# A change to a kernel

A Trainium2 kernel in raw Bass. Each change is traced through the code before it is run; then its result is given, and at the end why.

## The inputs

The reference program's inputs, by name, type and shape:

~~~text
x: float32 [4, 256, 128]
ctx_1024: float32 [4, 1601, 128]
mask_Bx1xSxS2_ff0: float32 [4, 1, 256, 1601]
L0_xattn_Wq: float32 [128, 128]
L0_xattn_bq: float32 [128]
L0_xattn_Wk: float32 [128, 128]
L0_xattn_bk: float32 [128]
L0_xattn_Wv: float32 [128, 128]
L0_xattn_bv: float32 [128]
L0_xattn_Wo: float32 [128, 128]
L0_xattn_bo: float32 [128]
L0_ffn_Wp: float32 [128, 128]
L0_ffn_sim_matrix: float32 [8, 128]
L0_ffn_temperature: float32 []
L0_ffn_W1: float32 [8, 128, 512]
L0_ffn_b1: float32 [8, 512]
L0_ffn_W2: float32 [8, 512, 128]
L0_ffn_b2: float32 [8, 128]
~~~

## The kernel

This version passes the check below. Parts that the changes do not touch are left out, as marked.

~~~python
from contextlib import ExitStack
import concourse.bass as bass
from concourse import mybir
ALU = mybir.AluOpType
ACT = mybir.ActivationFunctionType
AX_X = mybir.AxisListType.X
F32 = mybir.dt.float32
BF16 = mybir.dt.bfloat16
U32 = mybir.dt.uint32
P = 128
LN_EPS = 1e-5
L2_EPS = 1e-12
MASK_SCALE = -1e9
PARTS = 3
TERMS = [(0, 0), (0, 1), (0, 2), (1, 0), (1, 1), (2, 0)]
LAG = 2
def layer(nc, x, ctx_kv, mask, Wq, bq, Wk, bk, Wv, bv, Wo, bo, Wp, sim, temp, W1, b1, W2, b2, out):
    B, S, D = x.shape
    KV = ctx_kv.shape[1]
    E, _, F = W1.shape
    H = 16
    HD = D // H
    HG = 4
    PAIRS = H // 2
    PR = 2 * HD
    CROW = len(TERMS) * PR
    KROWS = CROW + PARTS
    NCH = -(-KV // P)
    KEYS = [min(P, KV - c * P) for c in range(NCH)]
    SLOTS = HG * NCH
    TT = S // P
    NT = B * TT
    FC = F // P
    EF = E * FC
    GW = D + E
    INV_SQRT_D = float(D) ** -0.5
    BANK = 512
    NK4 = -(-NCH // 4)
    NM2 = -(-NCH // 2)
    MB = 3
    before = [("bias", 0, 0)] + [("ctxT", 0, i) for i in range(NK4)] + [("kT", 0, i) for i in range(NK4)] + \
        [("xnT0", 0, i) for i in range(NT // 4)] + [("q", 0, i) for i in range(B * S // BANK)] + \
        [("shift", 0, 0)] + [("v", 0, i) for i in range(NK4)] + [("maskT", 0, i) for i in range(NM2)] + \
        [("simT", 0, 0), ("WpT", 0, 0), ("WpSim", 0, 0)]
    during = [(1, "v", 0, 2), (3, "v", 0, 3), (4, "oT", -1, 3), (5, "ctxT", 1, 0), (6, "onT", -1, 0),
              (7, "ctxT", 1, 1), (8, "wo", -1, 0), (9, "ctxT", 1, 2), (10, "ctxT", 1, 3), (11, "xnT", -1, 0),
              (12, "kT", 1, 0), (13, "gate", -1, 0), (14, "kT", 1, 1), (15, "kT", 1, 2), (16, "kT", 1, 3),
              (17, "combT", -1, 0), (18, "oT", 0, 0), (19, "b2", -1, 0), (24, "shift", 1, 0), (31, "oT", 0, 1),
              (40, "maskT", 1, 0), (42, "maskT", 1, 1), (43, "oT", 0, 2), (44, "maskT", 1, 2),
              (45, "v", 1, 0), (46, "maskT", 1, 3), (48, "maskT", 1, 4), (49, "v", 1, 1), (50, "maskT", 1, 5),
              (51, "maskT", 1, 6)]
    after = [("oT", B - 1, 3), ("onT", B - 1, 0), ("wo", B - 1, 0), ("xnT", B - 1, 0), ("gate", B - 1, 0),
             ("combT", B - 1, 0), ("b2", B - 1, 0)]
    BY_SCALAR = ("ctxT", "kT", "maskT", "onT")
    HALF = E // 2
    UPS = HALF * FC // 2
    DOWNS = HALF * TT
    BURST = [20, 36]
    DOWN = [21, 37]
    steps = list(before)
    at_slot = {}
    for b in range(B):
        for slot, kind, rel, part in during:
            if 0 <= b + rel < B and (kind, b + rel, part) not in before:
                at_slot[b, slot] = (len(steps), kind, b + rel, part)
                steps.append((kind, b + rel, part))
    first_after = len(steps)
    steps += after
    number = {s: n for n, s in enumerate(steps)}
    by_scalar = [sum(k in BY_SCALAR for k, _, _ in steps[:n + 1]) for n in range(len(steps))]
    by_vector = [n + 1 - by_scalar[n] for n in range(len(steps))]
    with ExitStack() as ctx:
        def sb(name, shape, dt=F32):
            return ctx.enter_context(nc.sbuf_tensor(name, shape, dt))
        def psum(name, shape):
            return ctx.enter_context(nc.psum_tensor(name, shape, F32))
        def sem(name):
            return ctx.enter_context(nc.semaphore(name))
        xs = sb("xs", [P, NT, D])
        ctx_nat = sb("ctx_nat", [P, NCH, D])
        mask_nat = sb("mask_nat", [P, MB, TT, 2 * P])
        maskT = sb("maskT", [P, NCH, S])
        ctxT = sb("ctxT", [P, KV])
        kT = sb("kT", [P, KV])
        kpart = [sb(f"kpart{i}", [P, KV], BF16) for i in range(PARTS)]
# ... lines 86 to 95 left out
        bv_all, bo_all = sb("bv_all", [P, D]), sb("bo_all", [P, D])
# ... lines 97 to 99 left out
        sim_rows = sb("sim_rows", [E, D])
        simT = sb("simT", [P, E])
        tiny = sb("tiny", [P, 16])
# ... lines 103 to 106 left out
        half = sb("half", [P, 2])
# ... lines 108 to 116 left out
        shift = sb("shift", [H, S])
# ... lines 118 to 121 left out
        onT = sb("onT", [P, S])
# ... lines 123 to 128 left out
        junk = sb("junk", [P, D])
# ... lines 130 to 143 left out
        qrest = xn1
        flat16 = flat.bitcast(BF16)
        qpart = [flat16[:, (4 + i) * B * S:(5 + i) * B * S] for i in range(PARTS)]
        w2_16 = w2[:, :, :].rearrange("p a d -> p (a d)").bitcast(BF16)
        qhalf = [w2_16[:, 2 * i * B * S:2 * (i + 1) * B * S].rearrange("p (b a s) -> p b a s", b=B, a=2)
                 for i in range(PARTS)]
# ... lines 150 to 154 left out
        def bank_of(n):
            return free[n % len(free)] if n < len(before) else misc
        def used_before(n):
            if n < len(before):
                return n - len(free) if n >= len(free) else None
            return n - 1
        x_in, w_in, ctx_in, w1_in, w2_in = (sem(n) for n in ("x_in", "w_in", "ctx_in", "w1_in", "w2_in"))
        mask_in = [sem(f"mask_in{i}") for i in range(MB)]
        k_in, q_in = sem("k_in"), sem("q_in")
        ks_in = [sem(f"ks_in{i}") for i in range(HG)]
        qs_in = [sem(f"qs_in{i}") for i in range(HG)]
        shift_in = sem("shift_in")
        out_done = sem("out_done")
        consts = sem("consts")
        pool_step = sem("pool_step")
        dve_step = sem("dve_step")
        zeroed = sem("zeroed")
        misc_full = sem("misc_full")
        act_took = sem("act_took")
        dve_took = sem("dve_took")
        scored = sem("scored")
        masked_done = sem("masked_done")
# ... lines 177 to 181 left out
        xn1_ready = sem("xn1_ready")
        kstat_done = sem("kstat_done")
        ksplit_done = sem("ksplit_done")
        qhalf_ready = sem("qhalf_ready")
# ... lines 186 to 189 left out
        sq_pool = sem("sq_pool")
# ... lines 191 to 198 left out
        sn_ready = sem("sn_ready")
        rsim_ready = sem("rsim_ready")
        block = ctx.enter_context(nc.Block())
        def rows(a, rep):
            return bass.AP(a.tensor, a.offset, [[0, rep]] + [list(d) for d in a.ap])
        @block.sync
        def _(sp):
            def load_ctx(b):
                full = (NCH - 1) * P
                if b > 0:
                    sp.wait_ge(misc_full, number["ctxT", b - 1, NK4 - 1] + 1)
                sp.dma_start(ctx_nat[:, 0:NCH - 1, :],
                             ctx_kv[b, 0:full, :].rearrange("(c p) d -> p c d", p=P)).then_inc(ctx_in, 16)
                sp.dma_start(ctx_nat[0:KEYS[-1], NCH - 1, :], ctx_kv[b, full:KV, :]).then_inc(ctx_in, 16)
            def load_mask(b, i0, i1):
                for i in range(i0, i1):
                    n = b * NM2 + i
                    if n >= MB:
                        sp.wait_ge(misc_full, number["maskT", (n - MB) // NM2, (n - MB) % NM2] + 1)
                    k0, k1 = 2 * i * P, min(2 * (i + 1) * P, KV)
                    sp.dma_start(mask_nat[:, n % MB, :, 0:k1 - k0],
                                 mask[b, 0].rearrange("(t p) k -> p t k", p=P)[:, :, k0:k1]).then_inc(mask_in[n % MB], 16)
            def stack_keys(b, hg):
                sp.wait_ge(ksplit_done, b + 1)
                if b > 0:
                    sp.wait_ge(scored, (b - 1) * SLOTS + (hg + 1) * NCH)
                for pair in (2 * hg, 2 * hg + 1):
                    for t, (kp, _) in enumerate(TERMS):
                        sp.dma_start(kstack[t * PR:(t + 1) * PR, pair, :],
                                     kpart[kp][pair * PR:(pair + 1) * PR, :]).then_inc(ks_in[hg], 16)
            def place_shift(b):
                sp.wait_ge(shift_ready, b + 1)
                for i in range(PARTS):
                    sp.dma_start(qstack[CROW + i:CROW + i + 1, b].rearrange("o p a s -> o (p a) s"),
                                 shift_part[i][:, :]).then_inc(shift_in, 16)
            load_ctx(0)
            sp.dma_start(wk[:, :], Wk).then_inc(k_in, 16)
            sp.dma_start(bias_rows[0:EF, :], b1.rearrange("e (c p) -> (e c) p", p=P)).then_inc(k_in, 16)
            sp.dma_start(bias_rows[EF:EF + 1, :], rows(bq, 1)).then_inc(k_in, 16)
            sp.dma_start(bias_rows[EF + 1:EF + 2, :], rows(bk, 1)).then_inc(k_in, 16)
            load_mask(0, 0, MB)
            stack_keys(0, 0)
            place_shift(0)
            stack_keys(0, 1)
            load_mask(0, MB, NM2)
            stack_keys(0, 2)
            stack_keys(0, 3)
            for b in range(B):
                if b == 0:
                    sp.dma_start(w1[:, :, :], W1.rearrange("e d f -> d e f")).then_inc(w1_in, 16)
                    for hg in range(HG):
                        sp.wait_ge(qs_in[hg], 16 * 2 * len(TERMS))
                    sp.dma_start(w2[:, :, :], W2.rearrange("e (c p) d -> p (e c) d", p=P)).then_inc(w2_in, 16)
                    load_ctx(1)
                if b + 1 < B:
                    stack_keys(b + 1, 0)
                    stack_keys(b + 1, 1)
                    if b + 2 < B:
                        load_ctx(b + 2)
                    place_shift(b + 1)
                    stack_keys(b + 1, 2)
                    load_mask(b + 1, 0, NM2)
                    stack_keys(b + 1, 3)
                if b > 0:
                    sp.wait_ge(result_ready, b)
                    sp.dma_start(out[b - 1].rearrange("(t p) d -> p t d", p=P),
                                 xs[:, (b - 1) * TT:b * TT, :]).then_inc(out_done, 16)
            sp.wait_ge(result_ready, B)
            sp.dma_start(out[B - 1].rearrange("(t p) d -> p t d", p=P), xs[:, (B - 1) * TT:, :]).then_inc(out_done, 16)
            sp.wait_ge(out_done, 16 * B)
        @block.gpsimd
        def _(pool):
            chain = [0]
            def link(ins):
                chain[0] += 1
                ins.then_inc(pool_step, 1)
                pool.wait_ge(pool_step, chain[0])
# ... lines 276 to 291 left out
            def split_keys(b):
                pool.wait_ge(act_took, by_scalar[number["kT", b, NK4 - 1]])
                if b > 0:
                    pool.wait_ge(ks_in[HG - 1], 16 * 2 * len(TERMS) * b)
                link(nc.gpsimd.tensor_copy(kpart[0][:, :], kT[:, :]))
                pool.wait_ge(kstat_done, b + 1)
                link(nc.gpsimd.tensor_tensor(kT[:, :], kT[:, :], kpart[0][:, :], ALU.subtract))
                link(nc.gpsimd.tensor_copy(kpart[1][:, :], kT[:, :]))
                nc.gpsimd.tensor_tensor(kpart[2][:, :], kT[:, :], kpart[1][:, :],
                                        ALU.subtract).then_inc(ksplit_done, 1)
            pool.wait_ge(qhalf_ready, 2 * PARTS)
            for hg in range(HG):
                for pair in (2 * hg, 2 * hg + 1):
                    for t, (_, qp) in enumerate(TERMS):
                        pool.dma_start(qstack[t * PR:(t + 1) * PR, :, pair],
                                       qhalf[qp][pair * PR:(pair + 1) * PR]).then_inc(qs_in[hg], 16)
            pool.wait_ge(sq_pool, 1)
            nc.gpsimd.tensor_tensor(tiny[0:E, 3:4], tiny[0:E, 2:3], minus_half[0:E, 0:1],
                                    ALU.pow).then_inc(rsim_ready, 1)
            for b in range(B + 1):
                if b > 0:
# ... lines 313 to 315 left out
                if b > 0:
                    pool.wait_ge(sq_pool, b + 1)
                    nc.gpsimd.tensor_tensor(rnorm[:, :], sumsq[:, :], minus_half[:, 0:TT],
                                            ALU.pow).then_inc(rnorm_ready, 1)
# ... lines 320 to 322 left out
        def _(pe):
            ffn_uses = [0]
            ffn_owner = []
            def ffn_bank():
                n = ffn_uses[0]
                ffn_uses[0] += 1
                if n >= 2:
                    who, count = ffn_owner[n - 2]
                    pe.wait_ge(gelu_done if who == "gelu" else down_taken, count)
                return ffn[n % 2]
            def misc_step(n, kind, b, i):
                m = used_before(n)
                if m is not None:
                    if steps[m][0] in BY_SCALAR:
                        pe.wait_ge(act_took, by_scalar[m])
                    else:
                        pe.wait_ge(dve_took, by_vector[m])
# ... lines 340 to 345 left out
                elif kind == "xnT0":
                    pe.wait_ge(xn1_ready, 4 * (i + 1))
                    for j in range(4):
                        c = 4 * i + j
# ... lines 350 to 396 left out
                elif kind == "onT":
                    pe.wait_ge(dve_took, by_vector[number["oT", b, HG - 1]])
                    for t in range(TT):
                        last = nc.tensor.transpose(misc[:, t * P:(t + 1) * P],
                                                   onat[:, t].rearrange("p h d -> p (h d)"), ident[:, :])
                elif kind == "wo":
                    pe.wait_ge(act_took, by_scalar[number["onT", b, 0]])
                    for t in range(TT):
                        last = nc.tensor.matmul(misc[:, t * D:(t + 1) * D], onT[:, t * P:(t + 1) * P], wo[:, :],
# ... lines 406 to 410 left out
                elif kind == "gate":
                    pe.wait_ge(dve_took, by_vector[number["xnT", b, 0]])
                    for t in range(TT):
                        last = nc.tensor.matmul(misc[:, t * GW:(t + 1) * GW], xn2T[:, t * P:(t + 1) * P], wg[:, :],
# ... lines 415 to 419 left out
                elif kind == "b2":
                    pe.wait_ge(dve_took, by_vector[number["combT", b, 0]])
                    for t in range(TT):
                        last = nc.tensor.matmul(misc[:, t * D:(t + 1) * D], combT[:, t * P:(t + 1) * P],
                                                b2_rows[:, :], start=True, stop=True)
                last.then_inc(misc_full, 1)
            def scores(b, hg, ch):
                g = b * SLOTS + hg * NCH + ch
                if ch == 0:
                    pe.wait_ge(ks_in[hg], 16 * 2 * len(TERMS) * (b + 1))
                    if b == 0:
                        pe.wait_ge(qs_in[hg], 16 * 2 * len(TERMS))
                    if hg == 0:
                        pe.wait_ge(shift_in, 16 * PARTS * (b + 1))
                if g >= 2:
                    pe.wait_ge(masked_done, g - 1)
                k = KEYS[ch]
                for j in range(2):
                    pair = 2 * hg + j
                    last = nc.tensor.matmul(score[g % 2][0:k, j * BANK:(j + 1) * BANK],
                                            kstack[:, pair, ch * P:ch * P + k],
                                            qstack[:, b, pair].rearrange("r a s -> r (a s)"),
                                            start=True, stop=True)
                last.then_inc(scored, 1)
            def values(g):
                b, hg, ch = g // SLOTS, g % SLOTS // NCH, g % NCH
                if ch == 0 and g > 0:
                    pe.wait_ge(pv_taken, g // NCH)
                pe.wait_ge(exp_done, g + 1)
                k = KEYS[ch]
                for j in range(4):
                    last = nc.tensor.matmul(pv[32 * j:32 * j + HD + 1, 0:S], vals[0:k, ch, 4 * hg + j, :],
                                            probs[0:k, g % 2, j * S:(j + 1) * S], start=(ch == 0),
                                            stop=(ch == NCH - 1), tile_position=(0, 32 * j))
                last.then_inc(pv_done, 1)
            def up(b, h):
                if b == 0 and h == 0:
                    pe.wait_ge(w1_in, 16)
                for i in range(0, HALF * FC, 2):
                    bank = ffn_bank()
                    for j in range(2):
                        e, c = h * HALF + (i + j) // FC, (i + j) % FC
                        last = nc.tensor.matmul(bank[:, j * S:(j + 1) * S], w1[:, e, c * P:(c + 1) * P], xn2T[:, :],
                                                start=True, stop=True)
                    last.then_inc(ffn_full, 1)
                    ffn_owner.append(("gelu", (2 * b + h) * UPS + i // 2 + 1))
            def down(b, h, u):
                e, t = u // TT, u % TT
                if u == 0:
                    pe.wait_ge(gelu_done, (2 * b + h + 1) * UPS)
                    if b == 0 and h == 0:
                        pe.wait_ge(w2_in, 16)
                bank = ffn_bank()
                for c in range(FC):
                    last = nc.tensor.matmul(bank[:, 0:D], hid[:, e * FC + c, t * P:(t + 1) * P],
                                            w2[:, (h * HALF + e) * FC + c, :], start=(c == 0), stop=(c == FC - 1))
                last.then_inc(ffn_full, 1)
                ffn_owner.append(("down", (2 * b + h) * DOWNS + u + 1))
            for n, (kind, b, i) in enumerate(before):
                misc_step(n, kind, b, i)
                pe.wait_ge(zeroed, 1)
            pe.wait_ge(act_took, by_scalar[len(before) - 1])
            pe.wait_ge(dve_took, by_vector[len(before) - 1])
            for b in range(B):
                for slot in range(SLOTS):
                    g = b * SLOTS + slot
                    scores(b, slot // NCH, slot % NCH)
                    if g >= LAG:
                        values(g - LAG)
                    if (b, slot) in at_slot:
                        misc_step(*at_slot[b, slot])
                    for h in range(2):
                        if b > 0 and slot == BURST[h]:
                            up(b - 1, h)
                        if b > 0 and slot in range(DOWN[h], DOWN[h] + 2 * DOWNS, 2):
                            down(b - 1, h, (slot - DOWN[h]) // 2)
            for g in range(B * SLOTS - LAG, B * SLOTS):
                values(g)
            for n in range(first_after, len(steps)):
                misc_step(n, *steps[n])
# ... lines 500 to 507 left out
        def _(act):
            def misc_step(n, kind, b, i):
                misc = bank_of(n)
                if kind in BY_SCALAR:
                    act.wait_ge(misc_full, n + 1)
                if kind == "ctxT":
                    if b > 0 and i == 0:
                        act.wait_ge(misc_full, number["v", b - 1, NK4 - 1] + 1)
                    k0, k1 = i * BANK, min((i + 1) * BANK, KV)
                    nc.scalar.activation(ctxT[:, k0:k1], misc[:, 0:k1 - k0], ACT.Copy).then_inc(act_took, 1)
                elif kind == "kT":
                    if b > 0 and i == 0:
                        act.wait_ge(ksplit_done, b)
                    elif b == 0 and i == 0:
                        act.wait_ge(dve_took, 1)
                    k0, k1 = i * BANK, min((i + 1) * BANK, KV)
                    nc.scalar.activation(kT[:, k0:k1], misc[:, 0:k1 - k0], ACT.Identity,
                                         bias=bias_cols[:, EF + 1:EF + 2]).then_inc(act_took, 1)
                elif kind == "maskT":
                    c0, c1 = 2 * i, min(2 * i + 2, NCH)
                    k = KEYS[c1 - 1]
                    nc.scalar.activation(maskT[0:k, c0:c1, :].rearrange("p c s -> p (c s)"),
                                         misc[0:k, 0:(c1 - c0) * S], ACT.Copy, scale=MASK_SCALE).then_inc(act_took, 1)
                elif kind == "onT":
                    nc.scalar.activation(onT[:, :], misc[:, 0:S], ACT.Copy).then_inc(act_took, 1)
                elif kind == "gate":
                    act.wait_ge(misc_full, n + 1)
                    for t in range(TT):
                        nc.scalar.activation(junk[:, :], misc[:, t * GW:t * GW + D], ACT.Square,
                                             accum_out=sumsq[:, t:t + 1]).then_inc(sq_done, 1)
                        act.wait_ge(sq_done, b * TT + t + 1)
            def weigh(b):
                act.wait_ge(diff_ready, b + 1)
                nc.scalar.activation(ediff[:, :], diff[:, :], ACT.Exp).then_inc(ediff_ready, 1)
            def exps(g):
                k = KEYS[g % NCH]
                act.wait_ge(masked_done, g + 1)
                if g >= 2:
                    act.wait_ge(pv_done, g - 1)
                nc.scalar.activation(probs[0:k, g % 2, :], masked[0:k, g % 2, :], ACT.Exp).then_inc(exp_done, 1)
            def gelus(b, h):
                if b > 0 or h > 0:
                    act.wait_ge(ffn_full, (2 * b + h) * (UPS + DOWNS))
                for n in range(UPS):
                    use = (2 * b + h) * (UPS + DOWNS) + n
                    act.wait_ge(ffn_full, use + 1)
                    for j in range(2):
                        i = 2 * n + j
                        k = h * HALF * FC + i
                        last = nc.scalar.activation(hid[:, i, :], ffn[use % 2][:, j * S:(j + 1) * S], ACT.Gelu,
                                                    bias=bias_cols[:, k:k + 1])
                    last.then_inc(gelu_done, 1)
            act.dma_start(xs[:, :, :], x.rearrange("b (t p) d -> p (b t) d", p=P)).then_inc(x_in, 16)
            act.dma_start(wq[:, :], Wq).then_inc(q_in, 16)
            for dst, src in ((wv[:, :], Wv), (bv_all[:, :], rows(bv, P)), (bo_all[:, :], rows(bo, P)),
                             (b2_rows[:, :], b2), (sim_rows[:, :], sim), (wp[:, :], Wp), (wo[:, :], Wo),
                             (tiny[:, 0:1], bass.AP(temp.tensor, temp.offset, [[0, P], [1, 1]]))):
                act.dma_start(dst, src).then_inc(w_in, 16)
            for n, (kind, b, i) in enumerate(before):
                misc_step(n, kind, b, i)
            for b in range(B):
                for slot in range(SLOTS):
                    exps(b * SLOTS + slot)
                    if (b, slot) in at_slot:
                        misc_step(*at_slot[b, slot])
                    if b > 0 and slot == 14:
                        weigh(b - 1)
                    if b > 0 and slot in BURST:
                        gelus(b - 1, BURST.index(slot))
            for n in range(first_after, len(steps)):
                misc_step(n, *steps[n])
            weigh(B - 1)
            gelus(B - 1, 0)
            gelus(B - 1, 1)
        @block.vector
        def _(dve):
            chain = [0]
            def link(ins):
                chain[0] += 1
                ins.then_inc(dve_step, 1)
                dve.wait_ge(dve_step, chain[0])
            def moments_of(tile, n):
                link(nc.vector.bn_stats(stats[:, n, :], tile))
                link(nc.vector.bn_aggr(moments[:, n, :], stats[:, n, :]))
            def split_keys_first():
                dve.wait_ge(act_took, by_scalar[number["kT", 0, NK4 - 1]])
                link(nc.vector.tensor_copy(kpart[0][:, :], kT[:, :]))
                link(nc.vector.tensor_tensor(kT[:, :], kT[:, :], kpart[0][:, :], ALU.subtract))
                link(nc.vector.tensor_copy(kpart[1][:, :], kT[:, :]))
                nc.vector.tensor_tensor(kpart[2][:, :], kT[:, :], kpart[1][:, :],
                                        ALU.subtract).then_inc(ksplit_done, 1)
            def key_extremes(b):
                dve.wait_ge(act_took, by_scalar[number["kT", b, NK4 - 1]])
                nc.vector.tensor_reduce(kmax[:, :], kT[:, :], AX_X, ALU.max,
                                        apply_absolute_value=True).then_inc(kstat_done, 1)
            def bound(b):
                dve.wait_ge(kstat_done, b + 1)
                link(nc.vector.tensor_scalar(ub[:, :], qs[:, b * S:(b + 1) * S], kmax[:, :], None, ALU.mult))
                nc.vector.scalar_tensor_tensor(out=ub[:, :], in0=ub[:, :], scalar=-1.0, in1=ub[:, :],
                                               op0=ALU.mult, op1=ALU.max).then_inc(ub_ready, 1)
            def misc_step(n, kind, b, i):
                if kind in BY_SCALAR:
# ... lines 610 to 614 left out
                elif kind == "xnT0":
                    nc.vector.tensor_copy(xn1T[:, i * BANK:(i + 1) * BANK], misc[:, :]).then_inc(dve_took, 1)
                elif kind == "q":
                    if i == 0:
                        dve.wait_ge(dve_took, 1)
                    sl = slice(i * BANK, (i + 1) * BANK)
                    nc.vector.tensor_scalar(qs[:, sl], misc[:, :], bias_cols[:, EF:EF + 1], INV_SQRT_D, ALU.add,
                                            ALU.mult).then_inc(dve_took, 1)
                    if i == B * S // BANK - 1:
                        dve.wait_ge(dve_took, by_vector[n])
                        link(nc.vector.tensor_copy(qpart[0], qs[:, :]))
                        link(nc.vector.tensor_tensor(qrest, qs[:, :], qpart[0], ALU.subtract))
                        link(nc.vector.tensor_copy(qpart[1], qrest))
                        link(nc.vector.tensor_tensor(qpart[2], qrest, qpart[1], ALU.subtract))
                        for part in range(PARTS):
                            for a in range(2):
                                nc.vector.tensor_scalar(
                                    qhalf[part][:, :, a, :], qpart[part].rearrange("p (b s) -> p b s", b=B),
                                    half[:, a:a + 1], None, ALU.mult).then_inc(qhalf_ready, 1)
                elif kind == "v":
                    c0, c1 = 4 * i, min(4 * i + 4, NCH)
                    k = KEYS[c1 - 1]
                    w = c1 - c0
                    bvv = bv_all[0:k, :].rearrange("p (h d) -> p h d", d=HD)
                    bvv = bass.AP(bvv.tensor, bvv.offset, [list(bvv.ap[0]), [0, w]] + [list(d) for d in bvv.ap[1:]])
                    nc.vector.tensor_tensor(vals[0:k, c0:c1, :, 0:HD],
                                            misc[0:k, 0:w * D].rearrange("p (c h d) -> p c h d", c=w, d=HD),
                                            bvv, ALU.add).then_inc(dve_took, 1)
                elif kind == "shift":
                    if b > 0:
                        dve.wait_ge(shift_in, 16 * PARTS * b)
                    nc.vector.tensor_copy(shift[:, :], misc[0:H, 0:S]).then_inc(dve_took, 1)
                    dve.wait_ge(dve_took, by_vector[n])
                    link(nc.vector.tensor_copy(shift_part[0][:, :], shift[:, :]))
                    link(nc.vector.tensor_tensor(shift[:, :], shift[:, :], shift_part[0][:, :], ALU.subtract))
                    link(nc.vector.tensor_copy(shift_part[1][:, :], shift[:, :]))
                    nc.vector.tensor_tensor(shift_part[2][:, :], shift[:, :], shift_part[1][:, :],
                                            ALU.subtract).then_inc(shift_ready, 1)
                elif kind == "simT":
                    nc.vector.tensor_copy(simT[:, :], misc[:, 0:E]).then_inc(dve_took, 1)
                elif kind == "WpT":
                    nc.vector.tensor_copy(wg[:, 0:D], misc[:, 0:D]).then_inc(dve_took, 1)
                elif kind == "WpSim":
                    nc.vector.tensor_copy(wg[:, D:GW], misc[:, 0:E]).then_inc(dve_took, 1)
                elif kind == "oT":
                    o = misc[:, 0:S].rearrange("p (t r) -> p t r", r=32)
                    link(nc.vector.reciprocal(rsum[:, :], o[:, :, HD]))
                    if i == 0 and b > 0:
                        dve.wait_ge(misc_full, number["onT", b - 1, 0] + 1)
                    r = bass.AP(rsum[:, :].tensor, rsum[:, :].offset,
                                [list(rsum[:, :].ap[0]), [4, TT], [1, 4], [0, HD]])
                    nc.vector.tensor_tensor(onat[:, :, 4 * i:4 * i + 4, :],
                                            misc[:, 0:S].rearrange("p (t j r) -> p t j r", t=TT, r=32)[:, :, :, 0:HD],
                                            r, ALU.mult).then_inc(dve_took, 1)
                elif kind == "wo":
                    at = slice(b * TT, (b + 1) * TT)
                    nc.vector.tensor_tensor(xs[:, at, :], xs[:, at, :],
                                            misc[:, 0:TT * D].rearrange("p (t d) -> p t d", t=TT),
                                            ALU.add).then_inc(dve_took, 1)
                    dve.wait_ge(dve_took, by_vector[n])
                    for t in range(TT):
                        moments_of(xs[:, b * TT + t, :], t)
                    nc.vector.tensor_scalar(var_eps[:, 0:TT], moments[:, 0:TT, 1], LN_EPS, None,
                                            ALU.add).then_inc(ve_ready, 1)
                elif kind == "xnT":
                    nc.vector.tensor_copy(xn2T[:, :], misc[:, 0:S]).then_inc(dve_took, 1)
                elif kind == "gate":
                    dve.wait_ge(sq_done, TT * (b + 1))
                    nc.vector.tensor_copy(graw[:, :, :], misc[:, 0:TT * GW].rearrange(
                        "p (t g) -> p t g", t=TT)[:, :, D:GW]).then_inc(dve_took, 1)
                    nc.vector.tensor_scalar(sumsq[:, :], sumsq[:, :], L2_EPS ** 2, None, ALU.max).then_inc(sq_pool, 1)
                elif kind == "combT":
                    nc.vector.tensor_copy(combT[:, :], misc[0:E, 0:S]).then_inc(dve_took, 1)
                elif kind == "b2":
                    at = slice(b * TT, (b + 1) * TT)
                    nc.vector.tensor_tensor(xs[:, at, :], xs[:, at, :],
                                            misc[:, 0:TT * D].rearrange("p (t d) -> p t d", t=TT),
                                            ALU.add).then_inc(dve_took, 1)
            def normalise(b):
                dve.wait_ge(rstd_ready, b + 2)
                for t in range(TT):
                    last = nc.vector.tensor_scalar(xn2[:, t, :], xs[:, b * TT + t, :], moments[:, t, 0:1],
                                                   rstd[:, t:t + 1], ALU.subtract, ALU.mult)
                    if t < TT - 1:
                        link(last)
                last.then_inc(xn2_ready, 1)
            def choose(b):
                dve.wait_ge(rnorm_ready, b + 1)
                for t in range(TT):
                    link(nc.vector.tensor_scalar(gsc[:, t, :], graw[:, t, :], rnorm[:, t:t + 1], tiny[:, 1:2],
                                                 ALU.mult, ALU.mult))
                    link(nc.vector.max(top[:, t, :], gsc[:, t, :]))
                    link(nc.vector.max_index(topi[:, t, :], top[:, t, :], gsc[:, t, :]))
                link(nc.vector.tensor_copy(topf[:, :, :], topi[:, :, :]))
                nc.vector.tensor_tensor(diff[:, :], top[:, :, 1], top[:, :, 0], ALU.subtract).then_inc(diff_ready, 1)
            def combine(b):
                dve.wait_ge(ediff_ready, b + 1)
                link(nc.vector.tensor_scalar(den[:, :], ediff[:, :], 1.0, None, ALU.add))
                link(nc.vector.reciprocal(p1[:, :], den[:, :]))
                link(nc.vector.tensor_tensor(p2[:, :], ediff[:, :], p1[:, :], ALU.mult))
                for t in range(TT):
                    link(nc.vector.tensor_scalar(hot[:, :], iota8[:, :], topf[:, t, 0:1], p1[:, t:t + 1],
                                                 ALU.is_equal, ALU.mult))
                    link(nc.vector.tensor_scalar(comb[:, t, :], iota8[:, :], topf[:, t, 1:2], p2[:, t:t + 1],
                                                 ALU.is_equal, ALU.mult))
                    link(nc.vector.tensor_tensor(comb[:, t, :], comb[:, t, :], hot[:, :], ALU.add))
                dve.sem_inc(comb_ready, 1)
            def add_mask(g):
                b, ch = g // SLOTS, g % NCH
                k = KEYS[ch]
                dve.wait_ge(scored, g + 1)
                if g % SLOTS < NCH:
                    dve.wait_ge(act_took, by_scalar[number["maskT", b, ch // 2]])
                if g >= 2:
                    dve.wait_ge(exp_done, g - 1)
                m = maskT[0:k, ch, :]
                m4 = bass.AP(m.tensor, m.offset, [list(m.ap[0]), [0, 4], list(m.ap[1])])
                nc.vector.tensor_tensor(masked[0:k, g % 2, :].rearrange("p (h s) -> p h s", h=4),
                                        score[g % 2][0:k, :].rearrange("p (h s) -> p h s", h=4), m4,
                                        ALU.add).then_inc(masked_done, 1)
            def take_values(hgn):
                dve.wait_ge(pv_done, (hgn + 1) * NCH)
                if hgn > 0:
                    dve.wait_ge(misc_full, number["oT", (hgn - 1) // HG, (hgn - 1) % HG] + 1)
                nc.vector.tensor_copy(osum[:, :], pv[:, 0:S]).then_inc(pv_taken, 1)
            def take_down(b, h, u):
                e, t = h * HALF + u // TT, u % TT
                use = (2 * b + h) * (UPS + DOWNS) + UPS + u
                dve.wait_ge(ffn_full, use + 1)
                taken = (2 * b + h) * DOWNS + u
                if h == 0 and u == 0:
                    dve.wait_ge(dve_took, by_vector[number["b2", b, 0]])
                if taken > 0:
                    dve.wait_ge(down_taken, taken)
                n2 = b * TT + t
                nc.vector.scalar_tensor_tensor(out=xs[:, n2, :], in0=ffn[use % 2][:, 0:D], scalar=comb[:, t, e:e + 1],
                                               in1=xs[:, n2, :], op0=ALU.mult, op1=ALU.add).then_inc(down_taken, 1)
            link(nc.vector.memset(vals[:, :, :, HD:HD + 1], 1.0))
            nc.vector.memset(pv[:, :], 0.0).then_inc(zeroed, 1)
            dve.wait_ge(x_in, 16)
            for n in range(NT):
                nc.vector.bn_stats(stats[:, n, :], xs[:, n, :]).then_inc(dve_step, 1)
            chain[0] += NT
            for n in range(NT):
                dve.wait_ge(dve_step, chain[0] - NT + n + 1)
                nc.vector.bn_aggr(moments[:, n, :], stats[:, n, :]).then_inc(dve_step, 1)
            chain[0] += NT
            dve.wait_ge(dve_step, chain[0])
            nc.vector.tensor_scalar(var_eps[:, :], moments[:, :, 1], LN_EPS, None, ALU.add).then_inc(ve_ready, 1)
            misc_step(0, *steps[0])
            dve.wait_ge(consts, 3)
# ... lines 766 to 768 left out
                                             AX_X, ALU.add))
            dve.wait_ge(rstd_ready, 1)
            for n in range(NT):
                nc.vector.tensor_scalar(xn1[:, n * D:(n + 1) * D], xs[:, n, :], moments[:, n, 0:1],
                                        rstd[:, n:n + 1], ALU.subtract, ALU.mult).then_inc(xn1_ready, 1)
            for n, (kind, b, i) in enumerate(before):
                if kind == "shift":
                    key_extremes(0)
                    split_keys_first()
                    bound(0)
                if kind == "v" and i == 0:
                    dve.wait_ge(w_in, 16 * 8)
                if kind == "simT":
                    link(nc.vector.reciprocal(tiny[:, 1:2], tiny[:, 0:1]))
                    link(nc.vector.tensor_tensor(junk[0:E, :], sim_rows[:, :], sim_rows[:, :], ALU.mult))
                    link(nc.vector.tensor_reduce(tiny[0:E, 4:5], junk[0:E, :], AX_X, ALU.add))
                    nc.vector.tensor_scalar(tiny[0:E, 2:3], tiny[0:E, 4:5], L2_EPS ** 2, None,
                                            ALU.max).then_inc(sq_pool, 1)
                    xv = xs[:, :, :]
                    bov = bass.AP(bo_all[:, :].tensor, bo_all[:, :].offset,
                                  [list(bo_all[:, :].ap[0]), [0, NT], [1, D]])
                    dve.wait_ge(xn1_ready, NT)
                    link(nc.vector.tensor_tensor(xv, xv, bov, ALU.add))
                    dve.wait_ge(rsim_ready, 1)
                    nc.vector.tensor_scalar(sim_rows[:, :], sim_rows[:, :], tiny[0:E, 3:4], None,
                                            ALU.mult).then_inc(sn_ready, 1)
                if n > 0:
                    misc_step(n, kind, b, i)
            dve.wait_ge(consts, 4)
            for b in range(B):
                for slot in range(SLOTS):
                    g = b * SLOTS + slot
                    if slot % NCH == LAG and g > LAG:
                        take_values(g // NCH - 1)
                    add_mask(g)
                    if (b, slot) in at_slot:
                        misc_step(*at_slot[b, slot])
                    if b + 1 < B and slot == 20:
                        key_extremes(b + 1)
                        bound(b + 1)
                    if b > 0:
                        if slot == 10:
                            normalise(b - 1)
                        if slot == 14:
                            choose(b - 1)
                        if slot == 16:
                            combine(b - 1)
# ... lines 816 to 834 left out
_INS = ["x", "ctx_1024", "mask_Bx1xSxS2_ff0", "L0_xattn_Wq", "L0_xattn_bq", "L0_xattn_Wk", "L0_xattn_bk",
        "L0_xattn_Wv", "L0_xattn_bv", "L0_xattn_Wo", "L0_xattn_bo", "L0_ffn_Wp", "L0_ffn_sim_matrix",
        "L0_ffn_temperature", "L0_ffn_W1", "L0_ffn_b1", "L0_ffn_W2", "L0_ffn_b2"]
def kernel(**inputs):
# ... lines 839 to 844 left out
    for name in _INS:
# ... lines 846 to 849 left out
        args.append(nc.dram_tensor(f"in_{name}_dram", a.shape, _mybir.dt.from_np(a.dtype), kind="ExternalInput").ap())
    shape = inputs["x"].shape
    args.append(nc.dram_tensor("out_0_dram", shape, _mybir.dt.float32, kind="ExternalOutput").ap())
# ... lines 853 to 856 left out
~~~

## The check

Each version is built for the chip and then run in the instruction-level simulator with its race detector on. The run must end, and the outputs must be finite and agree with the reference within bounds. A version can fail by a data race, a semaphore race, a deadlock, NaN or inf, wrong values, a read of memory that it has not written, or a refusal by the build. The simulator fills memory that was never written with NaN and refuses most reads of bytes that still belong to an earlier tile.

## Change 1, to the kernel above

~~~diff
--- before.py
+++ after.py
@@ -40,15 +40,15 @@
     MB = 3
     before = [("bias", 0, 0)] + [("ctxT", 0, i) for i in range(NK4)] + [("kT", 0, i) for i in range(NK4)] + \
         [("xnT0", 0, i) for i in range(NT // 4)] + [("q", 0, i) for i in range(B * S // BANK)] + \
-        [("shift", 0, 0)] + [("v", 0, i) for i in range(NK4)] + [("maskT", 0, i) for i in range(NM2)] + \
-        [("simT", 0, 0), ("WpT", 0, 0), ("WpSim", 0, 0)]
-    during = [(1, "v", 0, 2), (3, "v", 0, 3), (4, "oT", -1, 3), (5, "ctxT", 1, 0), (6, "onT", -1, 0),
+        [("shift", 0, 0)] + [("v", 0, i) for i in range(NK4)] + [("maskT", 0, i) for i in range(MB)]
+    first_batch = [(i, "maskT", 0, MB + i) for i in range(NM2 - MB)] + \
+        [(27, "simT", 0, 0), (29, "WpT", 0, 0), (32, "WpSim", 0, 0)]
+    during = [(0, "maskT", 0, 5), (1, "v", 0, 2), (2, "maskT", 0, 6), (3, "v", 0, 3), (4, "oT", -1, 3), (5, "ctxT", 1, 0), (6, "onT", -1, 0),
               (7, "ctxT", 1, 1), (8, "wo", -1, 0), (9, "ctxT", 1, 2), (10, "ctxT", 1, 3), (11, "xnT", -1, 0),
               (12, "kT", 1, 0), (13, "gate", -1, 0), (14, "kT", 1, 1), (15, "kT", 1, 2), (16, "kT", 1, 3),
               (17, "combT", -1, 0), (18, "oT", 0, 0), (19, "b2", -1, 0), (24, "shift", 1, 0), (31, "oT", 0, 1),
-              (40, "maskT", 1, 0), (42, "maskT", 1, 1), (43, "oT", 0, 2), (44, "maskT", 1, 2),
-              (45, "v", 1, 0), (46, "maskT", 1, 3), (48, "maskT", 1, 4), (49, "v", 1, 1), (50, "maskT", 1, 5),
-              (51, "maskT", 1, 6)]
+              (42, "maskT", 1, 0), (43, "oT", 0, 2), (44, "maskT", 1, 1), (46, "maskT", 1, 2),
+              (47, "v", 1, 0), (48, "maskT", 1, 3), (50, "maskT", 1, 4), (51, "v", 1, 1)]
     after = [("oT", B - 1, 3), ("onT", B - 1, 0), ("wo", B - 1, 0), ("xnT", B - 1, 0), ("gate", B - 1, 0),
              ("combT", B - 1, 0), ("b2", B - 1, 0)]
     BY_SCALAR = ("ctxT", "kT", "maskT", "onT")
@@ -60,7 +60,9 @@
     steps = list(before)
     at_slot = {}
     for b in range(B):
-        for slot, kind, rel, part in during:
+        own = {(kind, b + rel, part) for _, kind, rel, part in first_batch} if b == 0 else set()
+        for slot, kind, rel, part in sorted((first_batch if b == 0 else []) +
+                                            [s for s in during if (s[1], b + s[2], s[3]) not in own]):
             if 0 <= b + rel < B and (kind, b + rel, part) not in before:
                 at_slot[b, slot] = (len(steps), kind, b + rel, part)
                 steps.append((kind, b + rel, part))
@@ -161,6 +163,7 @@
         x_in, w_in, ctx_in, w1_in, w2_in = (sem(n) for n in ("x_in", "w_in", "ctx_in", "w1_in", "w2_in"))
         mask_in = [sem(f"mask_in{i}") for i in range(MB)]
         k_in, q_in = sem("k_in"), sem("q_in")
+        kcopy_done, krest_done, qsplit_done = sem("kcopy_done"), sem("krest_done"), sem("qsplit_done")
         ks_in = [sem(f"ks_in{i}") for i in range(HG)]
         qs_in = [sem(f"qs_in{i}") for i in range(HG)]
         shift_in = sem("shift_in")
@@ -239,8 +242,8 @@
             load_mask(0, 0, MB)
             stack_keys(0, 0)
             place_shift(0)
+            load_mask(0, MB, NM2)
             stack_keys(0, 1)
-            load_mask(0, MB, NM2)
             stack_keys(0, 2)
             stack_keys(0, 3)
             for b in range(B):
@@ -256,8 +259,8 @@
                     if b + 2 < B:
                         load_ctx(b + 2)
                     place_shift(b + 1)
+                    load_mask(b + 1, 0, NM2)
                     stack_keys(b + 1, 2)
-                    load_mask(b + 1, 0, NM2)
                     stack_keys(b + 1, 3)
                 if b > 0:
                     sp.wait_ge(result_ready, b)
@@ -483,11 +486,11 @@
             for b in range(B):
                 for slot in range(SLOTS):
                     g = b * SLOTS + slot
+                    if (b, slot) in at_slot:
+                        misc_step(*at_slot[b, slot])
                     scores(b, slot // NCH, slot % NCH)
                     if g >= LAG:
                         values(g - LAG)
-                    if (b, slot) in at_slot:
-                        misc_step(*at_slot[b, slot])
                     for h in range(2):
                         if b > 0 and slot == BURST[h]:
                             up(b - 1, h)
@@ -525,6 +528,8 @@
                                          bias=bias_cols[:, EF + 1:EF + 2]).then_inc(act_took, 1)
                 elif kind == "maskT":
                     c0, c1 = 2 * i, min(2 * i + 2, NCH)
+                    if b > 0:
+                        act.wait_ge(masked_done, b * SLOTS - NCH + c1)
                     k = KEYS[c1 - 1]
                     nc.scalar.activation(maskT[0:k, c0:c1, :].rearrange("p c s -> p (c s)"),
                                          misc[0:k, 0:(c1 - c0) * S], ACT.Copy, scale=MASK_SCALE).then_inc(act_took, 1)
@@ -565,15 +570,30 @@
                 act.dma_start(dst, src).then_inc(w_in, 16)
             for n, (kind, b, i) in enumerate(before):
                 misc_step(n, kind, b, i)
+                if kind == "kT" and i == NK4 - 1:
+                    act.wait_ge(act_took, by_scalar[n])
+                    nc.scalar.activation(kpart[0][:, :], kT[:, :], ACT.Copy).then_inc(kcopy_done, 1)
+                if kind == "q" and i == B * S // BANK - 1:
+                    act.wait_ge(qsplit_done, 1)
+                    for part in range(PARTS):
+                        for a in range(2):
+                            nc.scalar.activation(qhalf[part][:, :, a, :],
+                                                 qpart[part].rearrange("p (b s) -> p b s", b=B), ACT.Copy,
+                                                 scale=half[:, a:a + 1]).then_inc(qhalf_ready, 1)
+                if kind == "shift":
+                    act.wait_ge(krest_done, 1)
+                    nc.scalar.activation(kpart[1][:, :], kT[:, :], ACT.Copy).then_inc(kcopy_done, 1)
             for b in range(B):
                 for slot in range(SLOTS):
-                    exps(b * SLOTS + slot)
                     if (b, slot) in at_slot:
                         misc_step(*at_slot[b, slot])
-                    if b > 0 and slot == 14:
+                    if b * SLOTS + slot > 0:
+                        exps(b * SLOTS + slot - 1)
+                    if b > 0 and slot == 15:
                         weigh(b - 1)
                     if b > 0 and slot in BURST:
                         gelus(b - 1, BURST.index(slot))
+            exps(B * SLOTS - 1)
             for n in range(first_after, len(steps)):
                 misc_step(n, *steps[n])
             weigh(B - 1)
@@ -590,10 +610,11 @@
                 link(nc.vector.bn_stats(stats[:, n, :], tile))
                 link(nc.vector.bn_aggr(moments[:, n, :], stats[:, n, :]))
             def split_keys_first():
-                dve.wait_ge(act_took, by_scalar[number["kT", 0, NK4 - 1]])
-                link(nc.vector.tensor_copy(kpart[0][:, :], kT[:, :]))
-                link(nc.vector.tensor_tensor(kT[:, :], kT[:, :], kpart[0][:, :], ALU.subtract))
-                link(nc.vector.tensor_copy(kpart[1][:, :], kT[:, :]))
+                dve.wait_ge(kcopy_done, 1)
+                dve.wait_ge(kstat_done, 1)
+                nc.vector.tensor_tensor(kT[:, :], kT[:, :], kpart[0][:, :], ALU.subtract).then_inc(krest_done, 1)
+                bound(0)
+                dve.wait_ge(kcopy_done, 2)
                 nc.vector.tensor_tensor(kpart[2][:, :], kT[:, :], kpart[1][:, :],
                                         ALU.subtract).then_inc(ksplit_done, 1)
             def key_extremes(b):
@@ -625,12 +646,7 @@
                         link(nc.vector.tensor_copy(qpart[0], qs[:, :]))
                         link(nc.vector.tensor_tensor(qrest, qs[:, :], qpart[0], ALU.subtract))
                         link(nc.vector.tensor_copy(qpart[1], qrest))
-                        link(nc.vector.tensor_tensor(qpart[2], qrest, qpart[1], ALU.subtract))
-                        for part in range(PARTS):
-                            for a in range(2):
-                                nc.vector.tensor_scalar(
-                                    qhalf[part][:, :, a, :], qpart[part].rearrange("p (b s) -> p b s", b=B),
-                                    half[:, a:a + 1], None, ALU.mult).then_inc(qhalf_ready, 1)
+                        nc.vector.tensor_tensor(qpart[2], qrest, qpart[1], ALU.subtract).then_inc(qsplit_done, 1)
                 elif kind == "v":
                     c0, c1 = 4 * i, min(4 * i + 4, NCH)
                     k = KEYS[c1 - 1]
@@ -719,6 +735,20 @@
                                                  ALU.is_equal, ALU.mult))
                     link(nc.vector.tensor_tensor(comb[:, t, :], comb[:, t, :], hot[:, :], ALU.add))
                 dve.sem_inc(comb_ready, 1)
+            def norm_sim():
+                link(nc.vector.reciprocal(tiny[:, 1:2], tiny[:, 0:1]))
+                link(nc.vector.tensor_tensor(junk[0:E, :], sim_rows[:, :], sim_rows[:, :], ALU.mult))
+                link(nc.vector.tensor_reduce(tiny[0:E, 4:5], junk[0:E, :], AX_X, ALU.add))
+                nc.vector.tensor_scalar(tiny[0:E, 2:3], tiny[0:E, 4:5], L2_EPS ** 2, None,
+                                        ALU.max).then_inc(sq_pool, 1)
+                bov = bass.AP(bo_all[:, :].tensor, bo_all[:, :].offset,
+                              [list(bo_all[:, :].ap[0]), [0, NT], [1, D]])
+                dve.wait_ge(xn1_ready, NT)
+                link(nc.vector.tensor_tensor(xs[:, :, :], xs[:, :, :], bov, ALU.add))
+            def scale_sim():
+                dve.wait_ge(rsim_ready, 1)
+                nc.vector.tensor_scalar(sim_rows[:, :], sim_rows[:, :], tiny[0:E, 3:4], None,
+                                        ALU.mult).then_inc(sn_ready, 1)
             def add_mask(g):
                 b, ch = g // SLOTS, g % NCH
                 k = KEYS[ch]
@@ -775,23 +805,8 @@
                 if kind == "shift":
                     key_extremes(0)
                     split_keys_first()
-                    bound(0)
                 if kind == "v" and i == 0:
                     dve.wait_ge(w_in, 16 * 8)
-                if kind == "simT":
-                    link(nc.vector.reciprocal(tiny[:, 1:2], tiny[:, 0:1]))
-                    link(nc.vector.tensor_tensor(junk[0:E, :], sim_rows[:, :], sim_rows[:, :], ALU.mult))
-                    link(nc.vector.tensor_reduce(tiny[0:E, 4:5], junk[0:E, :], AX_X, ALU.add))
-                    nc.vector.tensor_scalar(tiny[0:E, 2:3], tiny[0:E, 4:5], L2_EPS ** 2, None,
-                                            ALU.max).then_inc(sq_pool, 1)
-                    xv = xs[:, :, :]
-                    bov = bass.AP(bo_all[:, :].tensor, bo_all[:, :].offset,
-                                  [list(bo_all[:, :].ap[0]), [0, NT], [1, D]])
-                    dve.wait_ge(xn1_ready, NT)
-                    link(nc.vector.tensor_tensor(xv, xv, bov, ALU.add))
-                    dve.wait_ge(rsim_ready, 1)
-                    nc.vector.tensor_scalar(sim_rows[:, :], sim_rows[:, :], tiny[0:E, 3:4], None,
-                                            ALU.mult).then_inc(sn_ready, 1)
                 if n > 0:
                     misc_step(n, kind, b, i)
             dve.wait_ge(consts, 4)
@@ -800,9 +815,13 @@
                     g = b * SLOTS + slot
                     if slot % NCH == LAG and g > LAG:
                         take_values(g // NCH - 1)
-                    add_mask(g)
                     if (b, slot) in at_slot:
                         misc_step(*at_slot[b, slot])
+                    add_mask(g)
+                    if b == 0 and slot == 12:
+                        norm_sim()
+                    if b == 0 and slot == 25:
+                        scale_sim()
                     if b + 1 < B and slot == 20:
                         key_extremes(b + 1)
                         bound(b + 1)
~~~

### Trace

1. Hunks in order.
- Step lists: `before` keeps maskT 0..2 and loses maskT 3..6, simT, WpT and WpSim. `first_batch` holds those for b=0. `during` puts maskT(b,5) and (b,6) at slots 0 and 2, and moves maskT(b+1,0..4) and v(b+1,0..1).
- Step building: `own` filter and a sort.
- Semaphores: kcopy_done, krest_done, qsplit_done.
- SP: `load_mask` moved ahead of `stack_keys(0, 1)` and of `stack_keys(b + 1, 2)`.
- PE: misc_step before scores and values.
- ACT: a masked_done wait for maskT; kpart[0], kpart[1] and qhalf written here; exps one slot late; weigh at slot 15; a last exps.
- DVE: split_keys_first rewritten; qhalf writes removed; norm_sim at slot 12 and scale_sim at slot 25 of batch 0; misc_step before add_mask.

2. Sizes. KROWS ≤ 128 and the slot table fit D=128, HD=8, CROW=96, S=256, TT=2, NCH=13, SLOTS=52, NK4=4, NM2=7. Batch 0 receives maskT 3,4,5,6 at slots 0..3. Its v(0,2) and v(0,3) are in `before` and drop out, and `own` removes maskT(0,5) and (0,6) from `during`. Slots 27, 29 and 32 are otherwise empty, so no at_slot key is overwritten. Every part is listed once. Steps keep increasing numbers in the order all three engines walk.

3. Banks. Can the first step after `before` meet a busy bank? The surviving `before` steps keep their indices, hence their `free` banks. PE then waits `act_took, by_scalar[len(before) - 1]` and `dve_took, by_vector[len(before) - 1]`, which drains them all. Later steps wait on n-1. WpT uses misc[:,0:128], legal in one bank.

4. mask_nat and SP. Load n waits for the PE step of n-3. For n=6 that is maskT(0,3), now PE's first action in slot 0, ahead of scores(0). It needs the load n=3, which waits only for maskT(0,0) in `before`. SP then issues stack_keys(0,1), needed at slot 13, and w1, w2 and load_ctx(1), the last needed at slot 5. None of these needs a PE action behind slot 5. In batch b+1 load i=3 waits for slot 42, i=6 for slot 48 (maskT(b+1,3)). stack_keys(b+1,2) and (b+1,3) follow, wanted at slots 26 and 39 of the next batch. maskT(b+1,0) at slot 42 needs load i=0, after place_shift, whose shift step is slot 24. No cycle.

5. maskT overwritten while hg 3 of the prior batch reads it? The wait is `b * SLOTS - NCH + c1`. For b=1, i=0: 41, so add_mask(40), chunk 1, is finished. For i=4: 49, chunk 9. For i=5: 51, chunk 11. For i=6: 52, chunk 12. All exact. Reachable too: at slot 42 ACT has issued exps through 40, and add_mask(40) needs exp_done 39 only. At slot 0 of the next batch ACT has issued exps(50), add_mask(50) needs exp_done 49. First reads: chunk 10 at slot 10 waits `by_scalar[number["maskT", b, ch // 2]]`, written at slot 0; chunk 12 at slot 12, written by slot 3.

6. The main pipeline after reordering. At PE's slot s, scores(s) needs add_mask(s-2), which needs exps(s-4). values(s-2) needs exps(s-2), issued in ACT iteration s-1 behind that slot's misc step. PE issued that step at the top of slot s-1. DVE at slot s waits for PE's step at the top of s, behind scores(s-1) and values(s-3); these need add_mask(s-3) and exps(s-3). Last trip: PE's tail values wait for exp_done 52B, met by the added `exps(B * SLOTS - 1)`.

7. At slots 1 and 3 vals are overwritten with less slack, because v now precedes values in its slot. v(b+1,0) at slot 47: values reached slot 44, chunk 5, needs 3. v(b+1,1) at 51: chunk 9, needs 7. v(b,2) at slot 1: values through global slot 50 of the prior batch, chunk 11, needs exactly 11. v(b,3) at slot 3: chunk 12 finished. The Trainium skill's TensorE page states that matmuls complete in program order, so misc_full covers them. The DVE wait on misc_full is in the lines left out (partly left out: misc_step).

8. FFN, gate and choice chain. Slot 13 gate: ACT squares before exps(12), DVE waits sq_done, no loop. Slot 14: choose follows add_mask(14). ACT slot 15: exps(14), then weigh. DVE slot 16: combine, after add_mask(16), which needs exps(14). combT at PE slot 17 has scores(16) issued. At slot 20 gelus follow exps(19); PE's up follows values(18). down at 21 follows values(19), already served. Slot 36 repeats this after down at 35. take_values at slot 15 needs values(12), PE slot 14; at slot 2 of a batch it needs global slot 51's values, PE slot 1, and exps(51) runs in ACT slot 0.

9. Key split. ACT waits `act_took, by_scalar[n]` before reading kT and writes kpart[0]. DVE reads kT for kmax, then waits kcopy_done 1 and kstat_done 1 before subtracting in place: both readers are finished. ACT waits krest_done before kpart[1]. DVE waits kcopy_done 2 before the last subtract, which also orders it behind its own kT write. ksplit_done therefore covers all three parts for SP. ACT's q block waits qsplit_done, issued by DVE before the shift branch, so the crossing waits resolve in order. kmax is read after kstat_done 1; ub_ready still precedes the shift step.

10. qhalf on ACT. qpart[0] and [1] finish under link, qpart[2] under qsplit_done. Six increments meet `qhalf_ready, 2 * PARTS`. `half` is a [P,1] scale operand; the Trainium skill's ScalarE page allows a per-partition pointer scale, and bf16 works. DVE passed `consts, 3` before the q step, which reaches ACT through qsplit_done, though the writer of `half` is left out. w2 overlays qhalf and its DMA still waits for all qs_in. What `flat` overlays is left out; SP passes ksplit_done, downstream of ACT's later kpart[1] copy, before w1 loads.

11. Sim work. norm_sim raises sq_pool to 1, pool raises rsim_ready, scale_sim at slot 25 follows, simT is slot 27. w_in was waited at v. xs gains bo at slot 12 after xn1_ready NT; its next user is wo(0) at slot 8 of batch 1. junk's ACT use is at slot 13 of batch 1. wg is complete by slot 32, gate much later. Pool now sits on sq_pool until slot 12, but its next visible duty, split_keys(1), needs kT from slot 16. sq_pool 2 comes only from gate(0).

12. Weighing. Riskiest new access: maskT rewritten during hg 3, closed by `act.wait_ge(masked_done, b * SLOTS - NCH + c1)`; next is v(b,2) at slot 1, covered with zero chunks to spare. The remaining doubt is a Copy activation with pointer scale and the unseen overlay of `flat`. No fault stands in the printed lines, so a pass is forecast.

Verdict before the run: it passes the check (chance of passing: 85 in 100).

### Result

The version passed the check.

## Why change 1 passed

A near version deadlocked:

~~~text
DeadlockException: Deadlock detected!
simulate(): machine quiescent with 6 timeline(s) still parked — deadlock:
  Core 0: DVE waits for PE, PE waits for DVE.
  Core 0: DVE is stuck at I-4435 (EventSemaphore, just before kernel.py:759): scored (Sem130) is 5 and must be >= 6. PE I-669 (Matmult, kernel.py:441) would add 1, but comes 6 instructions after I-662, where PE is stuck; 202 more instructions would add to it.
  Core 0: PE is stuck at I-662 (EventSemaphore, just before kernel.py:362): dve_took (Sem129) is 10 and must be >= 13. DVE I-4495 (TensorTensor, kernel.py:679) would add 1, but comes 33 instructions after I-4435, where DVE is stuck; 53 more instructions would add to it.
[cut]
~~~

From that version to this one (the hunks that bear on the fault; 2 others are left out):

~~~diff
--- before.py
+++ after.py
@@ -62,5 +61,7 @@
     at_slot = {}
     for b in range(B):
-        for slot, kind, rel, part in (first_batch if b == 0 else []) + during:
+        own = {(kind, b + rel, part) for _, kind, rel, part in first_batch} if b == 0 else set()
+        for slot, kind, rel, part in sorted((first_batch if b == 0 else []) +
+                                            [s for s in during if (s[1], b + s[2], s[3]) not in own]):
             if 0 <= b + rel < B and (kind, b + rel, part) not in before:
                 at_slot[b, slot] = (len(steps), kind, b + rel, part)
~~~

The easiest place to break is the step numbering. `used_before` returns `n - 1` for every later step, and `by_scalar` and `by_vector` count by list position. List order must therefore equal execution order. `first_batch` puts simT, WpT and WpSim at slots 27, 29 and 32, yet other batch 0 steps run before them. `sorted(...)` in the building loop orders all of batch 0 by slot, so ctxT(1,0) at slot 5 follows maskT(0,6) at slot 3.

The near version used `(first_batch if b == 0 else []) + during`. There the step just before ctxT(1,0) was WpSim, which runs at slot 32. The message fits. `before` holds ten vector steps (bias 1, xnT0 and q together 4 with B = 4, shift 1, v 4), and simT, WpT and WpSim make 13. PE waits for `dve_took` 13 and has 10. PE runs the slot 5 step ahead of `scores`, so `scored` stays at 5 while DVE's add_mask(5) needs 6. That the stuck step is ctxT(1,0) is likely, since the message names no step. The rule comes from the code. The earlier kernel took `during` alone, already in slot order, so it was protected.

On a chip. No chip run of this version is shown, and a pass in the simulator leaves that open.

The trace in hindsight. Step 2 decided it with "Steps keep increasing numbers in the order all three engines walk", and step 3 added that later steps wait on n-1. Both hold, but neither names `sorted(` as the cause nor asks what the unsorted list would do. Step 12 ranked maskT first instead. Step 5, "written at slot 0", holds for later batches only: in batch 0 maskT(0,5) is written at slot 2, still before slot 10. The other slot counts recount correctly: 41, 49, 51 and 52 for maskT, and chunks 5, 9 and 11 for vals. The pass settles, for the simulator, the doubts about the `flat` overlay, the pointer scale and the unseen `half` writer. Steps 7 and 10 rested partly on left-out lines.

To carry over. When steps are added to a schedule whose waits use list position (`n - 1`, cumulative counts), check that list order equals execution order in every batch, especially for entries placed at late slots.
